# A change to a kernel

A Trainium2 kernel in Tile. Each change is traced through the code before it is run; then its result is given, and at the end why.

## The inputs

The reference program's inputs, by name, type and shape:

~~~text
L0_attn_a_x: float32 [4, 512, 128]
L0_attn_a_W: float32 [400, 128]
L0_attn_b_Wi: float32 [128, 128]
L0_attn_b_Wf: float32 [128, 128]
L0_attn_b_Wg: float32 [128, 128]
L0_attn_b_conv_i: float32 [128, 4]
L0_attn_b_conv_f: float32 [128, 4]
L0_attn_b_g_norm_weight: float32 [128]
L0_attn_b_Wo: float32 [128, 128]
L0_ffn_gate_w: float32 [8, 128]
L0_ffn_expert_bias: float32 [8]
L0_ffn_w1: float32 [8, 128, 352]
L0_ffn_w2: float32 [8, 352, 128]
L0_ffn_w3: float32 [8, 128, 352]
~~~

## The kernel

This version passes the check below. Parts that the changes do not touch are left out, as marked.

~~~python
from contextlib import ExitStack
import concourse.bass as bass
import concourse.tile as tile
from concourse import mybir
from concourse.masks import make_identity
from concourse._compat import with_exitstack
FP = mybir.dt.float32
BF = mybir.dt.bfloat16
I32 = mybir.dt.int32
AF = mybir.ActivationFunctionType
ALU = mybir.AluOpType
AX = mybir.AxisListType
PSUM = bass.MemoryType.PSUM
P = 128
LN_EPS = 1e-5
ATT_EPS = 1e-7
RMS_EPS = 1e-5
NEG = -1.0e30
LOW = -3.0e38
ET = mybir.EngineType
@with_exitstack
def kernel_body(
    ctx: ExitStack,
    tc: tile.TileContext,
    x: bass.AP,
    W: bass.AP,
    Wi: bass.AP,
    Wf: bass.AP,
    Wg: bass.AP,
    conv_i: bass.AP,
    conv_f: bass.AP,
    g_norm: bass.AP,
    Wo: bass.AP,
    gate_w: bass.AP,
    expert_bias: bass.AP,
    w1: bass.AP,
    w2: bass.AP,
    w3: bass.AP,
    out: bass.AP,
):
    nc = tc.nc
    B, T, C = x.shape
    NB = T // P
    NH = W.shape[0] - 3 * C
    HS = C // NH
    HV = HS + 1
    NG = NH // 4
    NE, _, HID = w1.shape
    CK = conv_i.shape[1]
    FCH = [(f, min(P, HID - f)) for f in range(0, HID, P)]
    f0l = FCH[-1][0]
    HT = B // 2 * NB
    NS = (2 * HT * P + NE * (P - 1)) // P
    assert T == 4 * P and C == P and HS == 8
    const = ctx.enter_context(tc.tile_pool(name="const", bufs=1))
    resid = ctx.enter_context(tc.tile_pool(name="resid", bufs=B))
    lnp = ctx.enter_context(tc.tile_pool(name="ln", bufs=1))
    rp = ctx.enter_context(tc.tile_pool(name="route", bufs=1))
    ps_r = ctx.enter_context(tc.tile_pool(name="ps_r", bufs=3, space=PSUM))
    ps_1 = ctx.enter_context(tc.tile_pool(name="ps_1", bufs=1, space=PSUM))
    wnat = const.tile([P, 4, C], FP, tag="wnat", name="wnat")
    xs = []
    for b in range(B):
        xb = resid.tile([P, NB, C], FP, tag="x", name=f"x0_{b}")
        nc.sync.dma_start(out=xb, in_=x[b].rearrange("(n p) c -> p n c", p=P))
        xs.append(xb)
        if b == 0:
            nc.sync.dma_start(
                out=wnat[:, 0:3, :], in_=W[0 : 3 * C, :].rearrange("(k p) c -> p k c", p=P)
            )
            nc.sync.dma_start(out=wnat[:NH, 3, :], in_=W[3 * C : 3 * C + NH, :])
    gnat = const.tile([NE, C], FP, tag="gnat", name="gnat")
    bias8 = const.tile([P, NE], FP, tag="bias8", name="bias8")
    w13 = const.tile([P, NE, 2, HID], FP, tag="w13", name="w13")
    w2s = const.tile([P, NE, len(FCH), C], FP, tag="w2s", name="w2s")
    hw = const.tile([P, 4, C], FP, tag="hw", name="hw")
    cw = const.tile([P, 2, CK], FP, tag="cw", name="cw")
    gn = const.tile([P, 1], FP, tag="gn", name="gn")
    zero = const.tile([P, C], FP, tag="zero", name="zero")
    xg = [tc.dram_tile([NS * P, C], FP, name=f"xg_{q}") for q in range(2)]
    yg = [tc.dram_tile([NS * P, C], FP, name=f"yg_{q}") for q in range(2)]
    def later_loads():
        nc.sync.dma_start(out=gnat, in_=gate_w)
        nc.sync.dma_start(out=bias8, in_=expert_bias.partition_broadcast(P))
        nc.sync.dma_start(out=cw[:, 0, :], in_=conv_i)
        nc.sync.dma_start(out=cw[:, 1, :], in_=conv_f)
        nc.sync.dma_start(out=gn, in_=g_norm.unsqueeze(1))
        for k, w in enumerate((Wi, Wf, Wg, Wo)):
            nc.sync.dma_start(out=hw[:, k, :], in_=w)
        nc.sync.dma_start(out=w13[:, :, 0, :], in_=w1.rearrange("e c f -> c e f"))
        nc.sync.dma_start(out=w13[:, :, 1, :], in_=w3.rearrange("e c f -> c e f"))
        for k, (f0, fn) in enumerate(FCH):
            nc.sync.dma_start(
                out=w2s[:fn, :, k, :], in_=w2[:, f0 : f0 + fn, :].rearrange("e f c -> f e c")
            )
    def clear(q):
        nc.sync.dma_start(
            out=xg[q].rearrange("(n p) c -> p n c", p=P),
            in_=zero.unsqueeze(1).to_broadcast([P, NS, C]),
        )
    ident = const.tile([P, P], FP, tag="ident", name="ident")
    make_identity(nc, ident)
    ones = const.tile([P, P], FP, tag="ones", name="ones")
    nc.gpsimd.memset(ones, 1.0)
    upto = const.tile([P, P], FP, tag="upto", name="upto")
    nc.gpsimd.affine_select(
        out=upto, in_=ones, pattern=[[1, P]], compare_op=ALU.is_ge, fill=0.0,
        base=0, channel_multiplier=-1,
    )
    after = const.tile([P, P], FP, tag="after", name="after")
    nc.gpsimd.affine_select(
        out=after, in_=ones, pattern=[[-1, P]], compare_op=ALU.is_gt, fill=0.0,
        base=0, channel_multiplier=1,
    )
    negm = const.tile([P, P], FP, tag="negm", name="negm")
    negm4 = const.tile([P, 4, P], BF, tag="negm4", name="negm4")
    identb = const.tile([P, P], BF, tag="identb", name="identb")
    nc.vector.tensor_copy(identb, ident)
    mhalf = const.tile([P, 1], FP, tag="mhalf", name="mhalf")
    nc.vector.memset(mhalf, -0.5)
    aeps = const.tile([P, 1], FP, tag="aeps", name="aeps")
    nc.vector.memset(aeps, ATT_EPS)
    upto_b = const.tile([P, P], BF, tag="upto_b", name="upto_b")
    nc.vector.tensor_tensor(upto_b, upto, ident, ALU.subtract)
    ones_b = const.tile([P, P], BF, tag="ones_b", name="ones_b")
    nc.gpsimd.memset(ones_b, 1.0)
    kidx = const.tile([P, HT], FP, tag="kidx", name="kidx")
    jidx = const.tile([P, NS], FP, tag="jidx", name="jidx")
    nc.gpsimd.iota(
        kidx, pattern=[[P, HT]], base=0, channel_multiplier=0,
        allow_small_or_imprecise_dtypes=True,
    )
    nc.gpsimd.iota(
        jidx, pattern=[[1, NS]], base=0, channel_multiplier=0,
        allow_small_or_imprecise_dtypes=True,
    )
    nc.gpsimd.memset(w2s[HID - f0l :, :, len(FCH) - 1, :], 0.0)
    nc.gpsimd.memset(zero, 0.0)
    eidx = const.tile([P, NE], FP, tag="eidx", name="eidx")
    for e in range(NE):
        nc.gpsimd.memset(eidx[:, e : e + 1], float(e - NE))
    END = object()
    def ring(nm):
        return ps_r.tile([P, 2, T], FP, tag="r", name=nm)
    def run(stream):
        for _ in stream:
            pass
    def chain(*streams):
        for s in streams:
            yield from s
    def both(*streams):
        streams = list(streams)
        while streams:
            streams = [s for s in streams if next(s, END) is not END]
            yield
    def skip(n):
        for _ in range(n):
            yield
    def normed(xb, dst, nm):
        st = lnp.tile([P, NB, nc.vector.BN_STATS_DIM], FP, tag="st", name=f"st_{nm}", bufs=2)
        mv = lnp.tile([P, NB, nc.vector.BN_AGGR_DIM], FP, tag="mv", name=f"mv_{nm}", bufs=2)
        for n in range(NB):
            nc.vector.bn_stats(st[:, n, :], xb[:, n, :])
        for n in range(NB):
            nc.vector.bn_aggr(mv[:, n, :], st[:, n, :])
        rs = lnp.tile([P, NB], FP, tag="rs", name=f"rs_{nm}", bufs=2)
        nc.gpsimd.tensor_scalar(rs, mv[:, :, 1], LN_EPS, None, ALU.add)
        nc.gpsimd.tensor_tensor(rs, rs, mhalf[:, 0:1].to_broadcast([P, NB]), ALU.pow)
        yield
        for n in range(NB):
            nc.vector.tensor_scalar(
                dst[:, n, :], xb[:, n, :], mv[:, n, 0:1], rs[:, n : n + 1],
                ALU.subtract, ALU.mult,
            )
        yield
    def turned(dst, xn, nm):
        ps = ring(f"ps_{nm}")[:, 0, :]
        for n in range(NB):
            nc.tensor.transpose(ps[:, n * P : (n + 1) * P], xn[:, n, :], ident)
        nc.scalar.copy(dst, ps)
    def busy(ps, n):
        for _ in range(n):
            nc.tensor.matmul(
                ps, ident, ident.unsqueeze(1).to_broadcast([P, ps.shape[1] // P, P]),
                start=True, stop=True,
            )
    gT = const.tile([P, NE], FP, tag="gT", name="gT")
    hsel = const.tile([P, NG], FP, tag="hsel", name="hsel")
    wT = const.tile([P, 4, P], FP, tag="wT", name="wT")
    wfk = const.tile([P, CK, C], FP, tag="wfk", name="wfk")
    def weights():
        pw = ring("pw")
        p4 = pw[:, 0, :].rearrange("p (k c) -> p k c", k=4)
        for k in range(3):
            nc.tensor.transpose(p4[:, k, :], wnat[:, k, :], ident)
        nc.tensor.transpose(p4[:, 3, :NH], wnat[:NH, 3, :], ident[:NH, :NH])
        nc.scalar.copy(wT[:, 0:3, :], p4[:, 0:3, :])
        nc.scalar.copy(wT[:, 3, :NH], p4[:, 3, :NH])
        nc.vector.tensor_reduce(
            hsel, ident.rearrange("p (j g d) -> p g j d", g=NG, d=HS), AX.XY, ALU.add
        )
    def later_weights():
        pw = ring("pw2")
        nc.tensor.transpose(pw[:, 0, 0:NE], gnat, ident[:NE, :NE])
        nc.vector.tensor_copy(gT, pw[:, 0, 0:NE])
        dg = rp.tile([P, CK, C], FP, tag="xn", name="dg")
        nc.gpsimd.tensor_tensor(
            dg, ident.unsqueeze(1).to_broadcast([P, CK, C]),
            cw[:, 1, :].unsqueeze(2).to_broadcast([P, CK, C]), ALU.mult,
        )
        yield
        pc = ring("pc")[:, 0, :]
        nc.tensor.matmul(pc, ones, dg, start=True, stop=True)
        nc.vector.tensor_tensor(
            wfk, pc.rearrange("p (k c) -> p k c", k=CK),
            hw[:, 1, :].unsqueeze(1).to_broadcast([P, CK, C]), ALU.mult,
        )
        yield
    def attention(first_half_done):
        ctx_a = ExitStack()
        ap1 = ctx_a.enter_context(tc.tile_pool(name="a1", bufs=1))
        ap2 = ctx_a.enter_context(tc.tile_pool(name="a2", bufs=2))
        od = ps_1.tile([P, T], FP, tag="od", name="od")
        oo = ps_1.tile([P, T], FP, tag="oo", name="oo")
        spare, oo = oo[:, (NB - 1) * P :], oo[:, 0 : (NB - 1) * P]
        gst = []
        for k in range(2):
            gs = ap1.tile([P, 4, T], BF, tag=f"gs{k}", name=f"gs{k}")
            gt = ap1.tile([P, 4, T], BF, tag=f"gt{k}", name=f"gt{k}")
            gst.append((gs, gt))
        def clear_gst(k, eng):
            for t, w in zip(gst[k], (1.0019378662109375, -1.0058441162109375)):
                eng.memset(t.rearrange("p j t -> p (j t)").bitcast(FP), w)
        clear_gst(0, nc.vector)
        pairs = [(i, j) for j in range(NB - 1) for i in range(j + 1, NB)]
        NF = NB - 1
        made = {}
        def gates(b):
            xn = ap1.tile([P, NB, C], FP, tag="xn", name=f"xn_a{b}")
# ... lines 240 to 242 left out
            xnT = ap1.tile([P, T], FP, tag="xnT", name=f"xnT_{b}")
# ... lines 244 to 256 left out
            lq = ap1.tile([P, NB * NH], FP, tag="lq", name=f"lq_{b}")
            rneg = ap1.tile([P, NB * NH], FP, tag="rneg", name=f"rneg_{b}")
# ... lines 259 to 262 left out
            v = ap2.tile([P, NB, NH, HV], FP, tag="v", name=f"v_{b}", bufs=3)
# ... lines 264 to 273 left out
            qT = ap2.tile([P, T], FP, tag="qT", name=f"qT_{b}", bufs=3)
            nc.scalar.copy(qT, pp[:, 0, :])
            yield
            kf = ap2.tile([P, T], FP, tag="kf", name=f"kf_{b}", bufs=3)
# ... lines 278 to 285 left out
            G3 = ap1.tile([P, 3, NB * NH], BF, tag="G3", name=f"G3_{b}")
            rest = ap1.tile([P, NB * NH], FP, tag="rest", name=f"rest_{b}")
# ... lines 288 to 298 left out
            ab = ap2.tile([P, NF * NH + n1 + n2], FP, tag="ab", name=f"ab_{b}", bufs=3)
# ... lines 300 to 304 left out
            GT = ap1.tile([NB * NH, 3, P], BF, tag="GT", name=f"GT_{b}")
# ... lines 306 to 319 left out
            yb = ap2.tile([P, NB, NH, HV], FP, tag="yb", name=f"yb_{b}", bufs=3)
            o = ap2.tile([P, len(pairs), NH, HV], FP, tag="vo", name=f"vo_{b}", bufs=3)
# ... lines 322 to 335 left out
        def absolute(dst, src):
            nc.vector.tensor_scalar(
                dst.bitcast(I32), src.bitcast(I32), 0x7FFFFFFF, None, ALU.bitwise_and
            )
        ROUND = (
# ... lines 341 to 344 left out
        AT = {(t, 0): (0, t * P) for t in range(NB)}
        AT.update({(1, 1): (1, 0), (2, 1): (1, P), (3, 1): (1, 2 * P), (3, 3): (1, 3 * P)})
        AT.update({(2, 2): (2, 0), (3, 2): (2, P)})
        def keys(b, g):
            kT = ap2.tile([P, T], FP, tag="kT", name=f"kT_{b}_{g}")
            nc.gpsimd.tensor_scalar(kT, made[b][1], hsel[:, g : g + 1], None, ALU.mult)
            return kT
# ... lines 352 to 367 left out
        def scores(b, g, qT, kT, rnd):
# ... lines 369 to 379 left out
            for pair in range(2):
                pa = ap2.tile([P, 2, n], FP, tag=f"p{rnd}{pair}", name=f"p_{b}_{g}_{rnd}_{pair}")
# ... lines 382 to 384 left out
        def squared(pas):
            for pa in pas:
                nc.scalar.activation(pa, pa, AF.Square, bias=aeps)
        def faded(pas, rnd, dec):
            for pair, pa in enumerate(pas):
                hs = slice(2 * pair, 2 * pair + 2)
                if rnd == 1:
                    d = pa.rearrange("p u (k c) -> p u k c", c=P)[:, :, 0::3, :]
                    e = dec[:, 1::2, hs, :].rearrange("p k u c -> p u k c")
                else:
                    d, e = pa[:, :, 0:P], dec[:, rnd, hs, :]
                nc.gpsimd.tensor_tensor(d, d, e, ALU.mult)
# ... lines 397 to 413 left out
        def sums(b, g):
            oos = ap2.tile([P, (NB - 1) * P], FP, tag="oos", name=f"oos_{b}_{g}")
            nc.vector.tensor_copy(oos, oo)
            ods = ap2.tile([P, T], FP, tag="ods", name=f"ods_{b}_{g}")
            nc.scalar.copy(ods, od)
            return oos, ods
        def outputs(b, g, ab, yb, oos, ods):
# ... lines 421 to 426 left out
            yo = ap1.tile([P, NB - 1, 4, HV], FP, tag="yo", name=f"yo_{b}_{g}")
# ... lines 428 to 434 left out
        def finish(b, yb):
            rc = ap1.tile([P, NB * NH], FP, tag="rc", name=f"rc_{b}")
# ... lines 437 to 448 left out
        NST = len(steps)
        kts, decs, got = {}, {}, {}
# ... lines 451 to 465 left out
        def point(n, k):
            for b, st in enumerate(ahead):
                if NG * (b - 1) - 3 <= n < NG * max(b, 1) and (b < 2 or k % 2):
                    next(st, None)
            if k % 2 == 0:
                for st in ends:
                    next(st, None)
            if n > 2 * NG + 2 or (n, k) == (2 * NG + 2, 3):
                next(second, None)
        def decays(n):
            decs[n] = ap2.tile([P, NB, 4, P], FP, tag="dec", name=f"dec_{n}")
            for half in range(2):
                decay(*steps[n], half, decs[n])
        for n in range(NST + 2):
            on, prev = n < NST, 0 <= n - 1 < NST
            b, g = steps[min(n, NST - 1)]
            if n + 1 < NST:
                kts[n + 1] = keys(*steps[n + 1])
            tiles = got[n] = {}
            if on:
                tiles[0] = scores(b, g, made[b][0], kts[n], 0)
                squared(tiles[0])
            if prev:
                vb, vg = steps[n - 1]
                v, o = made[vb][2:4]
                values(vg, v, o, got[n - 1], ((0, 0), (1, 0), (2, 0), (1, 1), (2, 1)))
            point(n, 0)
            if on:
# ... lines 494 to 498 left out
            if prev:
                values(vg, v, o, got[n - 1], ((3, 0), (3, 1), (3, 2)))
            point(n, 1)
            if on:
                tiles[2] = scores(b, g, made[b][0], kts[n], 2)
            if prev:
                values(vg, v, o, got[n - 1], ((2, 2), (3, 3)))
                busy(spare, 2)
                copied = sums(vb, vg)
# ... lines 508 to 514 left out
            if n >= 2:
                tb, tg = steps[n - 2]
                outputs(tb, tg, *made[tb][4:6], *last)
                if tg == NG - 1:
                    ends.append(finish(tb, made[tb][5]))
            if prev:
                last = copied
            point(n, 3)
            if n == NG:
                run(later_weights())
                second = first_half_done()
                clear(0)
                clear(1)
        for st in ends:
            run(st)
        run(second)
        ctx_a.close()
    def seqs(q):
        return list(range(q * B // 2, (q + 1) * B // 2))
    dummy = const.tile([P, 1], FP, tag="dummy", name="dummy")
    def route(gen, q, got):
        nm = f"{gen}_{q}"
        xn = rp.tile([P, HT, C], FP, tag="xn", name=f"xn_{nm}")
        bs = seqs(q)
        for k, b in enumerate(bs):
            yield from normed(xs[b], xn[:, k * NB : (k + 1) * NB, :], f"f{nm}_{k}")
        xnT = rp.tile([P, HT, P], FP, tag="xnT", name=f"xnT_{nm}")
        for k in range(len(bs)):
            turned(
                xnT[:, k * NB : (k + 1) * NB, :].rearrange("p n t -> p (n t)"),
                xn[:, k * NB : (k + 1) * NB, :], f"{nm}_{k}",
            )
            yield
        pl = ring(f"pl_{nm}")[:, 0, 0 : HT * NE].rearrange("p (n e) -> p n e", e=NE)
        for n in range(HT):
            nc.tensor.matmul(pl[:, n, :], xnT[:, n, :], gT, start=True, stop=True)
        def small(tag, dt=FP):
            return rp.tile([P, HT, NE], dt, tag=tag, name=f"{tag}_{nm}")
        def col(tag, dt=FP):
            return rp.tile([P, HT], dt, tag=tag, name=f"{tag}_{nm}")
        def wide(c):
            return c.unsqueeze(2).to_broadcast([P, HT, NE])
        def each(c):
            return c.unsqueeze(1).to_broadcast([P, HT, NE])
        sc, key, hot1, hot2, tmp = (small(t) for t in ("sc", "key", "hot1", "hot2", "tmp"))
        hot = small("hot", BF)
        mx = col("mx")
        yield
        nc.vector.tensor_reduce(mx, pl, AX.X, ALU.max)
        nc.vector.tensor_tensor(sc, pl, wide(mx), ALU.subtract)
        nc.scalar.activation(sc, sc, AF.Exp)
        yield
        nc.vector.tensor_reduce(mx, sc, AX.X, ALU.add)
        nc.vector.reciprocal(mx, mx)
        nc.vector.tensor_tensor(sc, sc, wide(mx), ALU.mult)
        nc.vector.tensor_tensor(key, sc, each(bias8), ALU.add)
        best = col("best")
        for k, h in enumerate((hot1, hot2)):
            if k:
                nc.vector.scalar_tensor_tensor(key, hot1, LOW, key, ALU.mult, ALU.add)
            nc.vector.tensor_reduce(best, key, AX.X, ALU.max)
            nc.vector.tensor_tensor(tmp, key, wide(best), ALU.is_equal)
            nc.vector.tensor_tensor(tmp, tmp, each(eidx), ALU.mult)
            nc.vector.tensor_reduce(best, tmp, AX.X, ALU.min)
            nc.vector.tensor_tensor(h, wide(best), each(eidx), ALU.is_equal)
            yield
        nc.vector.tensor_tensor(hot, hot1, hot2, ALU.add)
        yield
        pp = ring(f"pp_{nm}")[:, 0, 0 : (HT + 1) * NE].rearrange("p (n e) -> p n e", e=NE)
        for n in range(HT):
            for m in range(n):
                nc.tensor.matmul(
                    pp[:, n, :], ones_b, hot[:, m, :], start=(m == 0), stop=False
                )
            nc.tensor.matmul(pp[:, n, :], upto_b, hot[:, n, :], start=(n == 0), stop=True)
        for m in range(HT):
            nc.tensor.matmul(
                pp[:, HT, :], ones_b, hot[:, m, :], start=(m == 0), stop=(m == HT - 1)
            )
        xk = []
        for k, h in enumerate((hot1, hot2)):
            nc.vector.tensor_tensor(tmp, sc, h, ALU.mult)
            nc.vector.tensor_reduce(mx, tmp, AX.X, ALU.add)
            t = rp.tile([P, HT, C], FP, tag=f"xk{k}", name=f"xk{k}_{nm}")
            nc.vector.tensor_tensor(t, xn, mx.unsqueeze(2).to_broadcast([P, HT, C]), ALU.mult)
            xk.append(t)
            yield
        cmp_ = rp.tile([P, NE, HT], FP, tag="cmp", name=f"cmp_{nm}")
        nc.vector.tensor_tensor(
            cmp_, pp[:, HT, :].unsqueeze(2).to_broadcast([P, NE, HT]),
            kidx.unsqueeze(1).to_broadcast([P, NE, HT]), ALU.is_gt,
        )
        nb = rp.tile([P, NE], FP, tag="nb", name=f"nb_{nm}")
        nc.vector.tensor_reduce(nb, cmp_, AX.X, ALU.add)
        end = rp.tile([P, NE], FP, tag="end", name=f"end_{nm}")
        nc.vector.tensor_tensor_scan(end, ones[:, 0:NE], nb, 0.0, ALU.mult, ALU.add)
        nc.vector.tensor_tensor(nb, end, nb, ALU.subtract)
        place = small("place")
        nc.vector.scalar_tensor_tensor(
            place, each(nb), float(P), pp[:, 0:HT, :], ALU.mult, ALU.add
        )
        slots = []
        for k, h in enumerate((hot1, hot2)):
            nc.vector.tensor_tensor(tmp, place, h, ALU.mult)
            nc.vector.tensor_reduce(mx, tmp, AX.X, ALU.add)
            t = rp.tile([P, HT], I32, tag=f"slot{k}", name=f"slot{k}_{nm}", bufs=2)
            nc.vector.tensor_copy(t, mx)
            slots.append(t)
        yield
        past = rp.tile([P, NS, NE], FP, tag="past", name=f"past_{nm}")
        nc.vector.tensor_tensor(
            past, jidx.unsqueeze(2).to_broadcast([P, NS, NE]),
            end.unsqueeze(1).to_broadcast([P, NS, NE]), ALU.is_ge,
        )
        ex = rp.tile([P, NS], FP, tag="ex", name=f"ex_{nm}")
        nc.vector.tensor_reduce(ex, past, AX.X, ALU.add)
        offs = rp.tile([P, (NS + 1) // 2 * 2, 2], I32, tag="offs", name=f"offs_{nm}", bufs=2)
        nc.vector.memset(offs, 0)
        for k, step in enumerate((2 * HID, len(FCH) * C)):
            nc.vector.tensor_scalar(
                offs[:, 0:NS, k], ex, float(NE - 1), float(step), ALU.min, ALU.mult
            )
        puts = []
        for n in range(HT):
            for k in range(2):
                put = nc.gpsimd.indirect_dma_start(
                    out=xg[q], out_offset=bass.IndirectOffsetOnAxis(
                        ap=slots[k][:, n : n + 1], axis=0),
                    in_=xk[k][:, n, :], in_offset=None,
                )
                nc.gpsimd.memset(dummy, 0.0)
                tc.declare_no_dep(
                    put.ins, group=f"put_{nm}", reason="no two tokens have the same place"
                )
                tc.add_to_no_dep_group(f"put_{nm}", put.ins)
                puts.append(put.ins)
                yield
        got.extend((slots, offs, puts))
    def expert_pools():
        fp1 = ctx.enter_context(tc.tile_pool(name="f1", bufs=1))
        fp2 = ctx.enter_context(tc.tile_pool(name="f2", bufs=2))
        HP = len(FCH) * P
        NHB = 4
        hs_ = []
        for k in range(NHB):
            h = fp1.tile([P, HP], FP, tag=f"h{k}", name=f"h{k}")
            nc.gpsimd.memset(h[:, HID:], 0.0)
            hs_.append(h)
        GR = 4
        loaded = {}
        def load(gen, q, got, u):
            n = min(GR, NS - u * GR)
            t = fp2.tile([P, GR, C], FP, tag="xb", name=f"xb_{gen}_{q}_{u}", bufs=3)
            ld = nc.sync.dma_start(
                out=t[:, 0:n, :],
                in_=xg[q][u * GR * P : (u * GR + n) * P, :].rearrange("(n p) c -> p n c", p=P),
            )
            for put in got[2]:
                tc.add_manual_dep(
                    ld.ins, put.name,
                    mybir.DependencyInfo(mybir.DependencyClass.Sync, mybir.DependencyReason.DATA),
                    reason="every row is in its place",
                )
            loaded[gen, q, u] = t
        def blocks(gen, q, got, side, ahead=None):
            nm = f"{gen}_{q}"
            slots, offs, puts = got
            w13f = w13.rearrange("p e w f -> p (e w f)")
            w2f = w2s.rearrange("p e k c -> p (e k c)")
            xT, hT, reg, yb = {}, {}, {}, {}
            def turn_x(u):
                n = min(GR, NS - u * GR)
                pt = ring(f"px_{nm}_{u}")[:, 0, :].rearrange("p (n c) -> p n c", c=C)
                for k in range(n):
                    nc.tensor.transpose(pt[:, k, :], loaded[gen, q, u][:, k, :], ident)
                t = fp2.tile([P, GR, P], FP, tag="xT", name=f"xT_{nm}_{u}")
                nc.vector.tensor_copy(t[:, 0:n, :], pt[:, 0:n, :])
                for k in range(n):
                    xT[u * GR + k] = t[:, k, :]
            def first(j):
                if j % 2 == 0:
                    why = "the expert was limited to the last"
                    _, vals = nc.values_load_multi_w_load_instructions(
                        offs[0:1, j : j + 2, :].rearrange("p j k -> p (j k)"),
                        engines=[ET.PE], min_val=0, max_val=(NE - 1) * 2 * HID,
                        skip_runtime_bounds_check_because=why,
                    )
                    for k in range(2):
                        reg[j + k] = tuple(
                            nc.s_assert_within(
                                vals[2 * k + w], 0, (NE - 1) * step,
                                skip_runtime_bounds_check_because=why,
                            )
                            for w, step in enumerate((2 * HID, len(FCH) * C))
                        )
                ph = ring(f"ph_{nm}_{j}")
                for w in range(2):
                    nc.tensor.matmul(
                        ph[:, w, 0:HID], xT[j], w13f[:, bass.ds(reg[j][0] + w * HID, HID)],
                        start=True, stop=True,
                    )
                sl = fp2.tile([P, HID], FP, tag="sl", name=f"sl_{nm}_{j}")
                nc.scalar.activation(sl, ph[:, 0, 0:HID], AF.Silu)
                nc.vector.tensor_tensor(
                    hs_[j % NHB][:, 0:HID], sl, ph[:, 1, 0:HID], ALU.mult
                )
            def turn_h(j):
                pt = ps_1.tile([P, T], FP, tag="od", name=f"pt_{nm}_{j}")[:, 0:HP]
                for k in range(len(FCH)):
                    cols = slice(k * P, (k + 1) * P)
                    nc.tensor.transpose(pt[:, cols], hs_[j % NHB][:, cols], ident)
                hT[j] = fp2.tile([P, HP], FP, tag="hT", name=f"hT_{nm}_{j}")
                nc.scalar.copy(hT[j], pt)
            def second(j):
                py = ps_1.tile([P, T], FP, tag="oo", name=f"py_{nm}_{j}")[:, 0:C]
                for k in range(len(FCH)):
                    nc.tensor.matmul(
                        py, hT[j][:, k * P : (k + 1) * P],
                        w2f[:, bass.ds(reg[j][1] + k * C, C)],
                        start=(k == 0), stop=(k == len(FCH) - 1),
                    )
                u, n = j // GR, j % GR
                if n == 0:
                    yb[u] = fp2.tile([P, GR, C], FP, tag="yb", name=f"yb_{nm}_{u}")
                nc.scalar.copy(yb[u][:, n, :], py)
                if n == GR - 1 or j == NS - 1:
                    nc.sync.dma_start(
                        out=yg[q][u * GR * P : (j + 1) * P, :].rearrange("(n p) c -> p n c", p=P),
                        in_=yb[u][:, 0 : n + 1, :],
                    )
            groups = (NS + GR - 1) // GR
            for u in range(2):
                if (gen, q, u) not in loaded:
                    load(gen, q, got, u)
            turn_x(0)
            for j in range(NS + 3):
                if j % GR == 0 and j // GR + 2 < groups:
                    load(gen, q, got, j // GR + 2)
                if j < NS:
                    first(j)
                if j % GR == 1 and j // GR + 1 < groups:
                    turn_x(j // GR + 1)
                if 2 <= j <= NS + 1:
                    turn_h(j - 2)
                if j >= 3:
                    second(j - 3)
                next(side, None)
                if j == NS - 2 and ahead is not None and ahead[2]:
                    for u in range(2):
                        load(*ahead, u)
        def combine(gen, q, got, i, store):
            nm = f"{gen}_{q}_{i}"
            slots, b = got[0], seqs(q)[i]
            yk = [
                fp1.tile([P, NB, C], FP, tag=f"yk{k}{i}", name=f"yk{k}_{nm}") for k in range(2)
            ]
            for n in range(NB):
                for k in range(2):
                    c = i * NB + n
                    nc.gpsimd.indirect_dma_start(
                        out=yk[k][:, n, :], out_offset=None, in_=yg[q],
                        in_offset=bass.IndirectOffsetOnAxis(ap=slots[k][:, c : c + 1], axis=0),
                    )
                    yield
            yield from skip(0 if store else 1)
            for k in range(2):
                nc.vector.tensor_tensor(xs[b], xs[b], yk[k], ALU.add)
            if store:
                nc.sync.dma_start(out=out[b].rearrange("(n p) c -> p n c", p=P), in_=xs[b])
            yield
        return load, blocks, combine
    def recurrence_pools():
        hp = ctx.enter_context(tc.tile_pool(name="h", bufs=1))
        PAD = CK - 1
        def hgrn(b):
            xn = hp.tile([P, NB, C], FP, tag="xn", name=f"xn_h{b}")
            yield from normed(xs[b], xn, f"h{b}")
            xnT = hp.tile([P, PAD + T], FP, tag="xnT", name=f"xnT_h{b}")
            nc.gpsimd.memset(xnT[:, 0:PAD], 0.0)
            turned(xnT[:, PAD:], xn, f"h{b}")
            yield
            pf = ring(f"pf_{b}")
            for k in range(CK):
                nc.tensor.matmul(
                    pf[:, 0, :], wfk[:, k, :], xnT[:, k : k + T],
                    start=(k == 0), stop=(k == CK - 1),
                )
            nc.tensor.matmul(pf[:, 1, :], hw[:, 0, :], xnT[:, PAD:], start=True, stop=True)
            def full(tag):
                return hp.tile([P, T], FP, tag=tag, name=f"{tag}_{b}", bufs=2)
            raw = hp.tile([P, PAD + T], FP, tag="raw", name=f"raw_{b}", bufs=2)
            nc.gpsimd.memset(raw[:, 0:PAD], 0.0)
            nc.scalar.copy(raw[:, PAD:], pf[:, 1, :])
            fg, si, sg, om, o, o2, acc = (
                full(t) for t in ("fg", "si", "sg", "om", "o", "o2", "acc")
            )
            nc.scalar.activation(fg, pf[:, 0, :], AF.Tanh, scale=0.5)
            yield
            nc.gpsimd.tensor_scalar(om, fg, -0.5, 0.5, ALU.mult, ALU.add)
            nc.gpsimd.tensor_scalar(fg, fg, 0.5, 0.5, ALU.mult, ALU.add)
            nc.vector.tensor_scalar(acc, raw[:, 0:T], cw[:, 0, 0:1], None, ALU.mult)
            nc.vector.scalar_tensor_tensor(
                acc, raw[:, 1 : 1 + T], cw[:, 0, 1:2], acc, ALU.mult, ALU.add
            )
            pg = ring(f"pg_{b}")[:, 0, :]
            nc.tensor.matmul(pg, hw[:, 2, :], xnT[:, PAD:], start=True, stop=True)
            yield
            for k in range(2, CK):
                nc.vector.scalar_tensor_tensor(
                    acc, raw[:, k : k + T], cw[:, 0, k : k + 1], acc, ALU.mult, ALU.add
                )
            nc.scalar.activation(sg, pg, AF.Silu)
            yield
            nc.scalar.activation(si, acc, AF.Silu)
            nc.gpsimd.tensor_tensor(si, si, om, ALU.mult)
            yield
            yield
            nc.vector.tensor_tensor_scan(o, fg, si, 0.0, ALU.mult, ALU.add)
            nc.scalar.activation(o2, o, AF.Square)
            yield
            nc.vector.scalar_tensor_tensor(sg, o, gn, sg, ALU.mult, ALU.mult)
            yield
            pss = ring(f"pss_{b}")
            for n in range(NB):
                cols = slice(n * P, (n + 1) * P)
                nc.tensor.matmul(
                    pss[:, 0, n : n + 1], o2[:, cols], ones[:, 0:1], start=True, stop=True
                )
            for n in range(NB):
                cols = slice(n * P, (n + 1) * P)
                nc.tensor.matmul(pss[:, 1, cols], sg[:, cols], hw[:, 3, :], start=True, stop=True)
            ym = hp.tile([P, NB, C], FP, tag="ym", name=f"ym_{b}", bufs=2)
            nc.scalar.copy(ym, pss[:, 1, :].rearrange("p (n c) -> p n c", c=C))
            rr = hp.tile([P, NB], FP, tag="rr", name=f"rr_{b}", bufs=2)
            nc.vector.tensor_scalar(rr, pss[:, 0, 0:NB], 1.0 / C, RMS_EPS, ALU.mult, ALU.add)
            nc.gpsimd.tensor_tensor(rr, rr, mhalf[:, 0:1].to_broadcast([P, NB]), ALU.pow)
            yield
            yield
            for n in range(NB):
                nc.vector.scalar_tensor_tensor(
                    xs[b][:, n, :], ym[:, n, :], rr[:, n : n + 1], xs[b][:, n, :],
                    ALU.mult, ALU.add,
                )
            yield
        return hgrn
    with tc.manual_schedule():
        nc.scalar.preload_act_table_set("natural_log_exp_and_others")
        gots = {(gen, q): [] for gen in (1, 2) for q in range(2)}
        busy(ring("busy_0")[:, 0, :], 3)
        weights()
        attention(lambda: route(1, 0, gots[1, 0]))
        load, blocks, combine = expert_pools()
        hgrn = recurrence_pools()
        def go(gen, q, side, ahead=None):
            blocks(gen, q, gots[gen, q], side, ahead and (*ahead, gots[ahead]))
        def then(gen, q, go_on):
            got = gots[gen, q]
            b0, b1 = seqs(q)
            if go_on:
                yield from both(
                    chain(combine(gen, q, got, 0, False), hgrn(b0)),
                    chain(skip(2 * NB), combine(gen, q, got, 1, False), hgrn(b1)),
                )
                yield from route(gen + 1, q, gots[gen + 1, q])
            else:
                yield from combine(gen, q, got, 0, True)
                yield from combine(gen, q, got, 1, True)
        s = route(1, 1, gots[1, 1])
        go(1, 0, s, (1, 1))
# ... lines 884 to 889 left out
        run(s)
        s = then(2, 0, False)
        go(2, 1, s)
        run(s)
        run(then(2, 1, False))
_INS = [
    "L0_attn_a_x", "L0_attn_a_W", "L0_attn_b_Wi", "L0_attn_b_Wf", "L0_attn_b_Wg",
# ... lines 897 to 899 left out
_OUTS = [((4, 512, 128), "float32")]
def kernel(**inputs):
    import numpy as _np
    import concourse.bacc as _bacc
    import concourse.tile as _tile
    from concourse import mybir as _mybir
    from concourse.bass_utils import run_bass_kernel_spmd as _run
    nc = _bacc.Bacc("TRN2", target_bir_lowering=False, num_devices=1)
    arrays, args = {}, []
    for name in _INS:
        a = _np.ascontiguousarray(inputs[name])
        arrays[f"in_{name}_dram"] = a
        args.append(nc.dram_tensor(f"in_{name}_dram", a.shape, _mybir.dt.from_np(a.dtype), kind="ExternalInput").ap())
    for i, (shape, dtype) in enumerate(_OUTS):
        dt = _mybir.dt.from_np(_np.dtype(dtype))
        args.append(nc.dram_tensor(f"out_{i}_dram", shape, dt, kind="ExternalOutput").ap())
    with _tile.TileContext(nc) as tc:
        kernel_body(tc, *args)
    r = _run(nc, [arrays], core_ids=[0])
    got = tuple(r.results[0][f"out_{i}_dram"] for i in range(len(_OUTS)))
    return got[0]
~~~

## The check

Each version is built for the chip and then run in the instruction-level simulator with its race detector on. The run must end, and the outputs must be finite and agree with the reference within bounds. A version can fail by a data race, a semaphore race, a deadlock, NaN or inf, wrong values, a read of memory that it has not written, or a refusal by the build. The simulator fills memory that was never written with NaN and refuses most reads of bytes that still belong to an earlier tile. Tile gives a tile its slot at its first write; tiles of one tag take their slots in the order in which the code first writes them, while other ready work may be reordered; a deadlock over slots is found when the kernel is built.

## Change 1, to the kernel above

~~~diff
--- before.py
+++ after.py
@@ -51,6 +51,8 @@
     f0l = FCH[-1][0]
     HT = B // 2 * NB
     NS = (2 * HT * P + NE * (P - 1)) // P
+    NR = 2 * HT * P
+    CW = C + 1
     assert T == 4 * P and C == P and HS == 8
     const = ctx.enter_context(tc.tile_pool(name="const", bufs=1))
     resid = ctx.enter_context(tc.tile_pool(name="resid", bufs=B))
@@ -76,9 +78,11 @@
     hw = const.tile([P, 4, C], FP, tag="hw", name="hw")
     cw = const.tile([P, 2, CK], FP, tag="cw", name="cw")
     gn = const.tile([P, 1], FP, tag="gn", name="gn")
-    zero = const.tile([P, C], FP, tag="zero", name="zero")
-    xg = [tc.dram_tile([NS * P, C], FP, name=f"xg_{q}") for q in range(2)]
-    yg = [tc.dram_tile([NS * P, C], FP, name=f"yg_{q}") for q in range(2)]
+    zero = const.tile([P, CW], FP, tag="zero", name="zero")
+    halves = [(gen, q) for gen in (1, 2) for q in range(2)]
+    xg = {h: tc.dram_tile([NS * P, CW], FP, name=f"xg_{h[0]}_{h[1]}") for h in halves}
+    yg = {h: tc.dram_tile([NR + P, C], FP, name=f"yg_{h[0]}_{h[1]}") for h in halves}
+    xk = [const.tile([P, HT, CW], FP, tag=f"xk{k}", name=f"xk{k}") for k in range(2)]
     def later_loads():
         nc.sync.dma_start(out=gnat, in_=gate_w)
         nc.sync.dma_start(out=bias8, in_=expert_bias.partition_broadcast(P))
@@ -93,10 +97,10 @@
             nc.sync.dma_start(
                 out=w2s[:fn, :, k, :], in_=w2[:, f0 : f0 + fn, :].rearrange("e f c -> f e c")
             )
-    def clear(q):
+    def clear(h):
         nc.sync.dma_start(
-            out=xg[q].rearrange("(n p) c -> p n c", p=P),
-            in_=zero.unsqueeze(1).to_broadcast([P, NS, C]),
+            out=xg[h].rearrange("(n p) c -> p n c", p=P),
+            in_=zero.unsqueeze(1).to_broadcast([P, NS, CW]),
         )
     ident = const.tile([P, P], FP, tag="ident", name="ident")
     make_identity(nc, ident)
@@ -136,6 +140,17 @@
     )
     nc.gpsimd.memset(w2s[HID - f0l :, :, len(FCH) - 1, :], 0.0)
     nc.gpsimd.memset(zero, 0.0)
+    rows = const.tile([P, 2 * HT + 1], I32, tag="rows", name="rows")
+    nc.gpsimd.iota(
+        rows[:, 0 : 2 * HT].rearrange("p (i n) -> p i n", n=NB), pattern=[[T, 4], [1, NB]],
+        base=0, channel_multiplier=NB,
+    )
+    nc.gpsimd.iota(rows[:, 2 * HT :], pattern=[[0, 1]], base=NR, channel_multiplier=1)
+    nc.gpsimd.tensor_copy(zero[:, C:CW].bitcast(I32), rows[:, 2 * HT :])
+    for k in range(2):
+        nc.gpsimd.tensor_copy(
+            xk[k][:, :, C].bitcast(I32), rows[:, k * HT : (k + 1) * HT]
+        )
     eidx = const.tile([P, NE], FP, tag="eidx", name="eidx")
     for e in range(NE):
         nc.gpsimd.memset(eidx[:, e : e + 1], float(e - NE))
@@ -523,8 +538,8 @@
             if n == NG:
                 run(later_weights())
                 second = first_half_done()
-                clear(0)
-                clear(1)
+                for h in halves:
+                    clear(h)
         for st in ends:
             run(st)
         run(second)
@@ -591,13 +606,12 @@
             nc.tensor.matmul(
                 pp[:, HT, :], ones_b, hot[:, m, :], start=(m == 0), stop=(m == HT - 1)
             )
-        xk = []
         for k, h in enumerate((hot1, hot2)):
             nc.vector.tensor_tensor(tmp, sc, h, ALU.mult)
             nc.vector.tensor_reduce(mx, tmp, AX.X, ALU.add)
-            t = rp.tile([P, HT, C], FP, tag=f"xk{k}", name=f"xk{k}_{nm}")
-            nc.vector.tensor_tensor(t, xn, mx.unsqueeze(2).to_broadcast([P, HT, C]), ALU.mult)
-            xk.append(t)
+            nc.vector.tensor_tensor(
+                xk[k][:, :, 0:C], xn, mx.unsqueeze(2).to_broadcast([P, HT, C]), ALU.mult
+            )
             yield
         cmp_ = rp.tile([P, NE, HT], FP, tag="cmp", name=f"cmp_{nm}")
         nc.vector.tensor_tensor(
@@ -638,18 +652,25 @@
         for n in range(HT):
             for k in range(2):
                 put = nc.gpsimd.indirect_dma_start(
-                    out=xg[q], out_offset=bass.IndirectOffsetOnAxis(
+                    out=xg[gen, q], out_offset=bass.IndirectOffsetOnAxis(
                         ap=slots[k][:, n : n + 1], axis=0),
                     in_=xk[k][:, n, :], in_offset=None,
                 )
-                nc.gpsimd.memset(dummy, 0.0)
-                tc.declare_no_dep(
-                    put.ins, group=f"put_{nm}", reason="no two tokens have the same place"
-                )
-                tc.add_to_no_dep_group(f"put_{nm}", put.ins)
+                alone(put, f"put_{nm}", "no two tokens have the same place")
                 puts.append(put.ins)
-                yield
-        got.extend((slots, offs, puts))
+                yield "dma"
+        got.extend((offs, puts, []))
+    def alone(put, group, why):
+        nc.gpsimd.memset(dummy, 0.0)
+        tc.declare_no_dep(put.ins, group=group, reason=why)
+        tc.add_to_no_dep_group(group, put.ins)
+    def behind(ld, puts, why):
+        for put in puts:
+            tc.add_manual_dep(
+                ld.ins, put.name,
+                mybir.DependencyInfo(mybir.DependencyClass.Sync, mybir.DependencyReason.DATA),
+                reason=why,
+            )
     def expert_pools():
         fp1 = ctx.enter_context(tc.tile_pool(name="f1", bufs=1))
         fp2 = ctx.enter_context(tc.tile_pool(name="f2", bufs=2))
@@ -664,21 +685,16 @@
         loaded = {}
         def load(gen, q, got, u):
             n = min(GR, NS - u * GR)
-            t = fp2.tile([P, GR, C], FP, tag="xb", name=f"xb_{gen}_{q}_{u}", bufs=3)
+            t = fp2.tile([P, GR, CW], FP, tag="xb", name=f"xb_{gen}_{q}_{u}", bufs=4)
             ld = nc.sync.dma_start(
                 out=t[:, 0:n, :],
-                in_=xg[q][u * GR * P : (u * GR + n) * P, :].rearrange("(n p) c -> p n c", p=P),
-            )
-            for put in got[2]:
-                tc.add_manual_dep(
-                    ld.ins, put.name,
-                    mybir.DependencyInfo(mybir.DependencyClass.Sync, mybir.DependencyReason.DATA),
-                    reason="every row is in its place",
-                )
+                in_=xg[gen, q][u * GR * P : (u * GR + n) * P, :].rearrange("(n p) c -> p n c", p=P),
+            )
+            behind(ld, got[1], "every row is in its place")
             loaded[gen, q, u] = t
         def blocks(gen, q, got, side, ahead=None):
             nm = f"{gen}_{q}"
-            slots, offs, puts = got
+            offs, _, sent = got
             w13f = w13.rearrange("p e w f -> p (e w f)")
             w2f = w2s.rearrange("p e k c -> p (e k c)")
             xT, hT, reg, yb = {}, {}, {}, {}
@@ -686,7 +702,7 @@
                 n = min(GR, NS - u * GR)
                 pt = ring(f"px_{nm}_{u}")[:, 0, :].rearrange("p (n c) -> p n c", c=C)
                 for k in range(n):
-                    nc.tensor.transpose(pt[:, k, :], loaded[gen, q, u][:, k, :], ident)
+                    nc.tensor.transpose(pt[:, k, :], loaded[gen, q, u][:, k, 0:C], ident)
                 t = fp2.tile([P, GR, P], FP, tag="xT", name=f"xT_{nm}_{u}")
                 nc.vector.tensor_copy(t[:, 0:n, :], pt[:, 0:n, :])
                 for k in range(n):
@@ -737,17 +753,21 @@
                 if n == 0:
                     yb[u] = fp2.tile([P, GR, C], FP, tag="yb", name=f"yb_{nm}_{u}")
                 nc.scalar.copy(yb[u][:, n, :], py)
-                if n == GR - 1 or j == NS - 1:
-                    nc.sync.dma_start(
-                        out=yg[q][u * GR * P : (j + 1) * P, :].rearrange("(n p) c -> p n c", p=P),
-                        in_=yb[u][:, 0 : n + 1, :],
-                    )
+            def send(j):
+                u, n = j // GR, j % GR
+                put = nc.gpsimd.indirect_dma_start(
+                    out=yg[gen, q], out_offset=bass.IndirectOffsetOnAxis(
+                        ap=loaded[gen, q, u][:, n, C:CW].bitcast(I32), axis=0),
+                    in_=yb[u][:, n, :], in_offset=None,
+                )
+                alone(put, f"send_{nm}", "no two results have the same row, but unread ones")
+                sent.append(put.ins)
             groups = (NS + GR - 1) // GR
             for u in range(2):
                 if (gen, q, u) not in loaded:
                     load(gen, q, got, u)
             turn_x(0)
-            for j in range(NS + 3):
+            for j in range(NS + 4):
                 if j % GR == 0 and j // GR + 2 < groups:
                     load(gen, q, got, j // GR + 2)
                 if j < NS:
@@ -756,27 +776,29 @@
                     turn_x(j // GR + 1)
                 if 2 <= j <= NS + 1:
                     turn_h(j - 2)
-                if j >= 3:
+                if 3 <= j <= NS + 2:
                     second(j - 3)
-                next(side, None)
+                if j >= 4:
+                    send(j - 4)
+                if next(side, None) != "dma":
+                    next(side, None)
                 if j == NS - 2 and ahead is not None and ahead[2]:
                     for u in range(2):
                         load(*ahead, u)
         def combine(gen, q, got, i, store):
-            nm = f"{gen}_{q}_{i}"
-            slots, b = got[0], seqs(q)[i]
-            yk = [
-                fp1.tile([P, NB, C], FP, tag=f"yk{k}{i}", name=f"yk{k}_{nm}") for k in range(2)
-            ]
-            for n in range(NB):
-                for k in range(2):
-                    c = i * NB + n
-                    nc.gpsimd.indirect_dma_start(
-                        out=yk[k][:, n, :], out_offset=None, in_=yg[q],
-                        in_offset=bass.IndirectOffsetOnAxis(ap=slots[k][:, c : c + 1], axis=0),
-                    )
-                    yield
-            yield from skip(0 if store else 1)
+            nm, b = f"{gen}_{q}_{i}", seqs(q)[i]
+            yk = []
+            for k in range(2):
+                t = fp1.tile([P, NB, C], FP, tag=f"yk{k}{i}", name=f"yk{k}_{nm}")
+                r = (2 * k + i) * T
+                ld = nc.sync.dma_start(
+                    out=t, in_=yg[gen, q][r : r + T, :].rearrange("(p n) c -> p n c", n=NB)
+                )
+                behind(ld, got[2], "every result is in its row")
+                yk.append(t)
+            yield
+            if not store:
+                yield from skip(2)
             for k in range(2):
                 nc.vector.tensor_tensor(xs[b], xs[b], yk[k], ALU.add)
             if store:
@@ -873,7 +895,7 @@
             if go_on:
                 yield from both(
                     chain(combine(gen, q, got, 0, False), hgrn(b0)),
-                    chain(skip(2 * NB), combine(gen, q, got, 1, False), hgrn(b1)),
+                    chain(combine(gen, q, got, 1, False), hgrn(b1)),
                 )
                 yield from route(gen + 1, q, gots[gen + 1, q])
             else:
~~~

### Trace

1. The diff, hunk by hunk.
- Constants: `NR = 2*HT*P` = 2048 and `CW = C+1` = 129 are added.
- DRAM and const: `zero` becomes [P,129]. `xg` and `yg` become one DRAM tile per (gen, q), with `yg` having 2176 rows. `xk0` and `xk1` move from pool `route` to `const`.
- `clear` takes h and copies 129 columns.
- `rows` (I32, 17 columns) is filled by two iotas. GpSimd copies put row numbers into column 128 of `zero` and `xk`.
- Four clears run at `n == NG`.
- `route` writes `xk[k][:, :, 0:C]`, puts into `xg[gen, q]` and yields "dma". `got` becomes (offs, puts, []).
- `alone` and `behind` are new helpers.
- `load`: tag `xb` is 129 wide with `bufs=4`.
- `turn_x` reads `0:C`. The store of `yb` becomes `send`, a scatter from GpSimd. The loop runs to NS+4 and `side` may advance twice per trip.
- `combine` uses plain loads and fewer yields.
- `then` drops `skip(2 * NB)` ahead of the second stream.

2. Row numbers. The iota gives i*512 + n + 4p with i 0..3 and n 0..3. `xk[k]` column c = 4i+n takes `rows` column 8k+c, so its value is (2k+i)*512 + 4p + n, at most 2047. `combine` reads from `r = (2 * k + i) * T` with "(p n) c", which is row r+4p+n for [p,n]. The two match. Pads hold 2048+p, at most 2175, and `yg` has 2176 rows, so all stay in bounds. Integers this small survive an fp32 datapath exactly, and the DMA has one dtype on both sides, so bits move unchanged.

3. Who writes column 128 before it is read? For `zero`: the memset, then the copy from `rows`, both before the clears. For `xk`: the copies stand near the start, and `route` later writes only 0:C. The column therefore persists over all four routes. Each of the four `xg` tiles is cleared once and filled once, so stale numbers from gen 1 cannot reach gen 2. All closed.

4. Does `yg` have all 2048 read rows written? Every (token, k) has a distinct place, its row number travels with it, and `send` runs j = 0..NS-1 (loop j 4..NS+3). `combine` of (1,0) runs as the side work of a later `blocks`, when `sent` is already full, and `behind(ld, got[2], ...)` waits for each send. Closed. Two sends may both write pad row 2048+p, inside a no-dep group. Nothing visible orders them, and the Trainium skill's DMA page states that DMAs through one engine or queue are not ordered. Their data are zeros and unread; a detector that resolves scattered rows might report this. It is a possible fault, kept open.

5. `xb` slots. Group u is loaded at j = 4(u-2) and last read by `send(4u+3)` at j = 4u+7. Group u+4 loads at j = 4u+8, so four slots suffice. The ahead loads at j = NS-2 come after sends up to NS-6. With G groups they take the slots of G-4 and G-3, whose last block is 4G-9. Since NS is at least 4G-3, NS-6 is at least 4G-9. Closed. `yb`: tile u+2 is first written at j = 4u+11, after the last send of u at 4u+7. Closed.

6. Space. `xb` grows from 6144 to 8320 bytes, and the rest grows by roughly 190 bytes. The full total cannot be formed because attention tiles are left out, and growth is small.

7. Helpers and legality. `alone` and `behind` are bound before any generator runs. The `send` offset is [P,1] I32 from SBUF on GpSimd, the engine for indirect DMA. `dummy` keeps its place after the put. Nothing fails here.

8. The side streams. Before: stream 1 began with `skip(2 * NB)` = 8 rounds, so `hgrn(b1)` trailed `hgrn(b0)` by 8. Now both are `chain(combine(...), hgrn(...))`. Each combine yields once, then twice from `skip(2)`, then once: 4 rounds for both. `both` calls b0 first and then b1 in every round, so the two recurrences run in lockstep:
- round 5: `normed` statistics for b0, then b1. Tags `st`, `mv` and `rs` have two slots.
- round 6: `xn_h0` is written, then `xn_h1`.
- round 7: b0 memsets `xnT_h0` and runs `turned`; b1 does the same for `xnT_h1`.
- round 8: b0's `pf` matmuls read `xnT_h0`; b1's `pf` matmuls read `xnT_h1`.
- round 9: b0's `pg` matmul reads `xnT_h0[:, PAD:]`; then b1's.
Whether `next(side, None)` is called once or twice per trip only changes the trip, not this relative order.

9. Does tag `xn` (pool `h`, `bufs=1`) lock? The write of `xn_h1` on VectorE waits for b0's transposes of round 7. Those read `xn_h0`, already written. PE work possibly placed between needs older hidden tiles and ring slots freed by VectorE work before the stalled write. This is a stall and by itself not a cycle.

10. Does tag `xnT` lock? `hp = tile_pool(name="h", bufs=1)` and `xnT = hp.tile([P, PAD + T], FP, tag="xnT", ...)` carry no override, so there is one slot. `xnT_h1` gets it only when `xnT_h0`'s last reader is done. That reader is `nc.tensor.matmul(pg, hw[:, 2, :], xnT[:, PAD:], ...)` of b0, round 9. Before it in TensorE order stands b1's round 8 `nc.tensor.matmul(pf[:, 0, :], wfk[:, k, :], xnT[:, k : k + T], ...)`, which reads `xnT_h1`. The chain is: `pf_1` waits for data in `xnT_h1`; that waits for the slot; the slot waits for `pg_0`; `pg_0` stands behind `pf_1`.

11. Could the scheduler hoist `pg_0` above `pf_1`? Both are `ring(...)` tiles of tag "r" in `ps_r`. Tiles of one tag are first written in code order, so `pg_0`'s first write may not precede `pf_1`'s first write, which is the blocked matmul. Three ring slots do not help, because the order binds, not the count. The cycle closes under reordering too.

12. Did the old spacing avoid this? With an offset of 8, b1's `xnT` memset came 8 rounds after b0's, well past b0's round 9. The removed `skip(2 * NB)` was what kept the single slot free. The tags with `bufs=2` (`raw`, `fg`, `ym`) tolerate the overlap; `xnT` does not.

13. Is the path reached? `then` with `go_on` true is the only route that fills gen 2's `got`, which `go(2, 1, s)` needs. Lines 884 to 889 are left out, but gen 2 cannot run without it.

14. Weighing. The `xnT` slot cycle is certain on every schedule and is met while the kernel is built, before any simulation. The overlapping pad-row scatters are only a possible race, and later. The forecast is a deadlock over the single `xnT` slot, found by the build.

Verdict before the run: it deadlocks (chance of passing: 4 in 100).

### Result

The version deadlocked.

~~~text
DeadlockException: Deadlock detected!
Tile xb_1_1_4_4142 (needed by I-4143, InstDMACopy from kernel.py::689) is waiting for a slot of tag 'xb' of pool 'f2' (bufs=4); all of that tag's slots are held by xb_1_1_0_3796, xb_1_1_1_3798, xb_1_1_2_3807, xb_1_1_3_3974.
Tile xnT_h1_3932 (needed by I-3933, InstMemset from kernel.py::815) is waiting for a slot of tag 'xnT' of pool 'h' (bufs=1); all of that tag's slots are held by xnT_h0_3924.
If the tiles on a line above must be live at the same time, raise bufs= for their tag or give some of them another tag.
  line 938, in kernel: with _tile.TileContext(nc) as tc:
~~~

## Trying a fix

Steps 8 to 12 found this fault: `xnT_h1` waits at its memset for the one `xnT` slot that `xnT_h0` holds. The `xb_1_1_4` line is likely its consequence: `send` queues on GpSimd behind that memset. Step 9's early `xn_h1` write favours restoring the stagger over a second `xnT` slot.

~~~diff
--- before.py
+++ after.py
@@ -896,5 +896,5 @@
                 yield from both(
                     chain(combine(gen, q, got, 0, False), hgrn(b0)),
-                    chain(combine(gen, q, got, 1, False), hgrn(b1)),
+                    chain(skip(2 * NB), combine(gen, q, got, 1, False), hgrn(b1)),
                 )
                 yield from route(gen + 1, q, gots[gen + 1, q])
~~~

Both combines last four rounds, so `hgrn(b1)` again trails by eight: `xnT_h1` is written in round 15, after `pg_0` in round 9, and `xn_h1` in round 14, after the transposes of round 7. No space is added. Sends of `xb` groups then precede the loads that reuse their slots. The main risk is a fault hidden so far: unordered pad-row scatters, the left-out space total, or the new row-number columns. Passing is likelier than not. Chance of passing: 77 in 100.

The patched version failed with a data race.

~~~text
RaceCondition: Single-core race (core 0)
WRITE(yg_1_0_98) without proper synchronization with prior op WRITE(yg_1_0_98) that updates DMASW3_49 to 64, but this WRITE only waited on DMASW3_49 >= 48. Both are SDMA packets (numbered per (queue, engine) ring, over the whole run, in the order their producers registered them): prior is packet #27 on SWDGE queue 0 (qPoolDynamic) engine 14; current is packet #29 on SWDGE queue 0 (qPoolDynamic) engine 14: same ring (engine 14), but no packet from #27 up to (not including) #29 carries DMB or WB, and a bit on the later packet itself orders nothing before it. Remedy: DMB or WB on the earlier pack [cut]
[cut]
~~~

### A second try, on top of the first

The deadlock is gone, and a race that it hid now shows; step 5's slot count holds. Two writes to `yg_1_0_98` are unordered: the prior brings DMASW3_49 to 64, the current one waited only for 48. Packets #27 and #29 share engine 14's ring, where a write after an earlier write is not ordered. The rest is cut. The overlap is step 4's open point: `zero` puts 2048+p in column 128 of every block, so pads of two blocks at partition p scatter to one row. `alone(put, f"send_{nm}", ...)` drops Tile's order between sends, although its own reason admits shared rows. A repair can order the sends or separate their rows. Ordering needs no second source for `clear`. The `put_{nm}` group stays: its places are distinct.

~~~diff
--- before.py
+++ after.py
@@ -761,5 +761,4 @@
                     in_=yb[u][:, n, :], in_offset=None,
                 )
-                alone(put, f"send_{nm}", "no two results have the same row, but unread ones")
                 sent.append(put.ins)
             groups = (NS + GR - 1) // GR
~~~

Outside the group, each send is a tracked write of the same `yg` tile, so Tile makes it wait for the previous send's full completion. Within one send the rows are distinct: real rows by token, pads by partition. Each wait points backward in code order, so no cycle arises, and no memory is added. What remains is a fault later in the run, such as in the plain loads of `combine`; the full trace of those found none, so passing is likely. Chance of passing: 84 in 100.

The patched version passed the check.

The run bears out both causes: with the stagger back and the sends tracked, the version passed in the simulator, not run on a chip. Together the patches cure both faults. The second adds more order than needed: sends that share no pad row also lose their overlap. The first takes back the dropped `skip(2 * NB)`.

## Why change 1 failed

One rule that suffices comes from the check's own text: tiles of one tag are first written in code order; inside `tc.manual_schedule()` TensorE also issues its instructions in the order written. It keeps b0's `pg` behind b1's `pf`, so the only `xnT` slot cannot be freed. What protected these lines before the change was `skip(2 * NB)`.

The second fault has another rule. Within one ring a write after an earlier write is not ordered, and nothing is ordered across engines. Completion waits between the sends of blocks that share a pad row cure this, and separate rows would too. The rows in question are never read, so the race put no wrong value into the output.

On a chip. The build stops while the instructions are being ordered, so no program exists and nothing reaches a chip.

The trace in hindsight. The forecast was right. Steps 8, 10 and 11 decided it: lockstep, one `xnT` slot, and the order of the `r` tiles. Step 12 says "well past b0's round 9", but that number belongs to the new code. In the old code `combine` took 10 rounds, so b0's memset stood in round 13, its `pg` in round 15 and b1's memset in round 21. The gap of 8 stands.

Step 9 rested partly on a guess about work placed between; the message lists no wait on `xn`, and the patched version, with the stagger restored, does not test it. Step 13 passed over left-out lines, and the names in the message confirm that the path is reached. Step 4's shared pad rows, kept open as a possible fault, were a real race for the check once the deadlock was gone.

To carry over. When a change removes a stagger between two generators that share a pool, list each tag with fewer slots than the tiles that can now overlap, and check whether the first tile's last reader is written after an instruction that needs the second tile, also through the write order of a shared PSUM tag. Where a change also takes scatters out of Tile's ordering, check that no two of them write one row, rows that nobody reads included.
